# A change to a kernel

A Trainium2 kernel in raw Bass. Each change is traced through the code before it is run; then its result is given, and at the end why.

## The inputs

From the reference program:

~~~python
kernel_name = 'mk_hybrid_d2_jaxref_r4_c755e7'
~~~

The reference program's inputs, by name, type and shape:

~~~text
L0_attn_a_x: float32 [4, 1024, 256]
L0_attn_a_ln_g: float32 [256]
L0_attn_a_ln_b: float32 [256]
L0_attn_a_W_in: float32 [256, 1024]
L0_attn_a_conv_w: float32 [512, 1, 4]
L0_attn_a_conv_b: float32 [512]
L0_attn_a_W_xproj: float32 [512, 48]
L0_attn_a_W_dt: float32 [16, 512]
L0_attn_a_b_dt: float32 [512]
L0_attn_a_A_log: float32 [512, 16]
L0_attn_a_D: float32 [512]
L0_attn_a_W_out: float32 [512, 256]
L0_attn_b_w: float32 [256]
L0_attn_b_u: float32 [256]
L0_attn_b_rk: float32 [256]
L0_attn_b_rv: float32 [256]
L0_attn_b_rr: float32 [256]
L0_attn_b_crk: float32 [256]
L0_attn_b_crr: float32 [256]
L0_attn_b_Wk: float32 [256, 256]
L0_attn_b_Wv: float32 [256, 256]
L0_attn_b_Wr: float32 [256, 256]
L0_attn_b_Wck: float32 [1024, 256]
L0_attn_b_Wcv: float32 [256, 1024]
L0_attn_b_Wcr: float32 [256, 256]
L0_attn_b_ln1_g: float32 [256]
L0_attn_b_ln1_b: float32 [256]
L0_attn_b_ln2_g: float32 [256]
L0_attn_b_ln2_b: float32 [256]
L0_ffn_W_router: float32 [8, 256]
L0_ffn_b_router: float32 [8]
L0_ffn_experts_inter: float32 [8, 256, 1024]
L0_ffn_experts_out: float32 [8, 1024, 256]
L1_attn_a_A_log: float32 [256, 16]
L1_attn_a_D_param: float32 [256]
L1_attn_a_W_delta: float32 [256, 256]
L1_attn_a_b_delta: float32 [256]
L1_attn_a_W_B: float32 [256, 16]
L1_attn_a_W_C: float32 [256, 16]
L1_attn_a_W_router: float32 [256, 4]
L1_attn_a_Wg: float32 [4, 256, 512]
L1_attn_a_Wu: float32 [4, 256, 512]
L1_attn_a_Wd: float32 [4, 512, 256]
L1_attn_a_wn_exp: float32 [4, 512]
L1_attn_a_norm_w: float32 [256]
L1_attn_b_wq: float32 [256, 64]
L1_attn_b_bq: float32 [64]
L1_attn_b_wqc: float32 [64, 128]
L1_attn_b_bqc: float32 [128]
L1_attn_b_wqr: float32 [256, 128]
L1_attn_b_bqr: float32 [128]
L1_attn_b_wkv: float32 [256, 64]
L1_attn_b_bkv: float32 [64]
L1_attn_b_wkr: float32 [256, 128]
L1_attn_b_bkr: float32 [128]
L1_attn_b_wkc: float32 [64, 128]
L1_attn_b_bkc: float32 [128]
L1_attn_b_wv: float32 [64, 256]
L1_attn_b_bv: float32 [256]
L1_attn_b_wo: float32 [256, 256]
L1_attn_b_bo: float32 [256]
L1_ffn_Wr: float32 [256, 16]
L1_ffn_Wg: float32 [16, 256, 128]
L1_ffn_Wu: float32 [16, 256, 128]
L1_ffn_Wd: float32 [16, 128, 256]
L1_ffn_Sg: float32 [256, 256]
L1_ffn_Su: float32 [256, 256]
L1_ffn_Sd: float32 [256, 256]
~~~

## The kernel

This version passes the check below. Parts that the changes do not touch are left out, as marked.

~~~python
import itertools
from contextlib import ExitStack
import numpy as np
import concourse.bass as bass
from concourse import mybir
F32, BF16, I32 = mybir.dt.float32, mybir.dt.bfloat16, mybir.dt.int32
ACT, ALU, AX = mybir.ActivationFunctionType, mybir.AluOpType, mybir.AxisListType
P = 128
NB, L, D = 4, 1024, 256
T_ALL = NB * L
NT = T_ALL // P
DT = D // P
# ... lines 13 to 21 left out
    def up(self):
        self.n += 1
        return self.sem, self.step
# ... lines 25 to 43 left out
        self.V, self.S, self.G, self.T, self.Q = (
            Queue(e) for e in (nc.vector, nc.scalar, nc.gpsimd, nc.tensor, nc.sync))
# ... lines 46 to 93 left out
    def sb(self, name, shape, dt=F32):
        return self.stack.enter_context(self.K.nc.sbuf_tensor(self.tag + name, shape, dt))
    def ps(self, name, shape, dt=F32):
# ... lines 97 to 119 left out
        V, s = self.K.V, i % self.sets
# ... lines 121 to 136 left out
        V, s = self.K.V, i % self.sets
# ... lines 138 to 155 left out
        V = self.K.V
# ... lines 157 to 258 left out
        V, ns = self.K.V, self.ns
# ... lines 260 to 289 left out
        S, ns = self.K.S, self.ns
# ... lines 291 to 376 left out
    V, S, G, T, Q = K.V, K.S, K.G, K.T, K.Q
    X = K.X
# ... lines 379 to 639 left out
class Routing:
# ... lines 641 to 659 left out
        self.before = M.sb("count_before", [P, E])
# ... lines 661 to 677 left out
        S = self.K.S
# ... lines 679 to 687 left out
    def vector_route(self, made, part=0, bias=None, normalise=False):
# ... lines 689 to 691 left out
        V, e = K.V, K.V.e
# ... lines 693 to 701 left out
        then(e.tensor_reduce(red[:], p[:], AX.X, ALU.max))
        e.tensor_tensor(p[:], p[:], last(red[:], E), ALU.subtract).then_inc(*self.centred.up())
        V.wait_ge(*self.raised.at(part))
        then(e.tensor_reduce(red[:], p[:], AX.X, ALU.add))
# ... lines 706 to 709 left out
        for i in range(2):
            then(e.tensor_reduce(weight[i], a[:], AX.X, ALU.max))
            then(e.tensor_tensor(b[:], a[:], last(weight[i], E), ALU.is_equal))
            then(e.tensor_tensor(b[:], b[:], mid(self.rev[:], n), ALU.mult))
            then(e.tensor_reduce(red[:], b[:], AX.X, ALU.max))
# ... lines 715 to 728 left out
        if self.cap is None:
            then(e.tensor_scalar(self.keep[:], mid(K.iota[:, 0:n], E), float(P), None, ALU.mult))
            then(e.tensor_tensor(self.small[:], last(self.cum[:, :, n - 1], n), self.keep[:], ALU.is_gt))
            then(e.tensor_reduce(self.nt[:], self.small[:], AX.X, ALU.add))
# ... lines 733 to 735 left out
            then(e.tensor_reduce(self.ef[:], self.ej[:], AX.X, ALU.add))
# ... lines 737 to 748 left out
        for i in range(2):
            if self.cap is not None:
                then(e.tensor_tensor(b[:], oh[i][:], a[:], ALU.mult))
                then(e.tensor_reduce(red[:], b[:], AX.X, ALU.add))
# ... lines 753 to 757 left out
            then(e.tensor_reduce(fl[:], b[:], AX.X, ALU.add))
# ... lines 759 to 799 left out
        V, K = self.K.V, self.K
# ... lines 801 to 828 left out
        S, K = self.K.S, self.K
# ... lines 830 to 853 left out
        S = self.K.S
# ... lines 855 to 865 left out
        K, V, tiles = self.K, self.K.V, chunk_tiles(c)
# ... lines 867 to 881 left out
def moe0_stage(K, W):
    V, S, G, T, Q = K.V, K.S, K.G, K.T, K.Q
    E, I = 8, 1024
# ... lines 885 to 983 left out
    def tensor():
# ... lines 985 to 1010 left out
        for e in range(E):
# ... lines 1012 to 1014 left out
            for i in range(KI):
                for half, freed in ((0, relu_v), (1, relu_s)):
                    T.wait_ge(*freed.at(e * KI + i - 1))
                    for k in range(DT):
                        made = T.e.matmul(hb[half][:, 0:HALF], w_in[r][:, k, i * P:(i + 1) * P],
                                          xsT[r][:, k, half * HALF:(half + 1) * HALF], start=k == 0, stop=k == DT - 1)
# ... lines 1021 to 1051 left out
class Lane:
    def __init__(self, K, M, i):
        tile = lambda n, shape: M.sb(f"l{i}_{n}", shape)
        self.xn, self.hh = (tile(n, [P, TPC, D]) for n in ("xn", "hh"))
        self.xa, self.mx, self.pp, self.aa = (tile(n, [P, DT, 1 + CH]) for n in ("xa", "mx", "pp", "aa"))
# ... lines 1057 to 1060 left out
def rwkv_stage(K, W):
    V, S, G, T, Q = K.V, K.S, K.G, K.T, K.Q
    X = K.X
    HID = 4 * D
    KH = HID // P
    NEG = -1e38
# ... lines 1067 to 1078 left out
    carry = {n: [M.sb(f"carry_{n}{i}", [P, DT, 1]) for i in range(2)] for n in ("xa", "mx", "rr", "pp", "aa", "xb")}
# ... lines 1080 to 1093 left out
    def vector():
# ... lines 1095 to 1111 left out
        def chunk(c):
# ... lines 1113 to 1145 left out
            column("mx", b.mx, c, NEG)
            V.wait_ge(*kw)
            for d in range(DT):
                mx = own(V.e.tensor_tensor_scan(
                    b.mx[:, d, 1:], vec[:, d, WD:WD + 1].to_broadcast([P, CH]), b.kw[:, d, :],
                    b.mx[:, d, 0:1], ALU.add, ALU.max))
            V.wait_ge(*mx)
            save("mx", b.mx[:, :, CH:], c)
            V.wait_ge(*product.at(6 * c + 5))
            V.e.tensor_tensor(b.ea[:], b.mx[:, :, 0:CH], b.mx[:, :, 1:], ALU.subtract).then_inc(*step.up())
            V.e.tensor_tensor(b.eb[:], b.kw[:], b.mx[:, :, 1:], ALU.subtract).then_inc(*shifted.up())
# ... lines 1157 to 1172 left out
            V.wait_ge(*own(V.e.tensor_tensor(b.pp[:, :, 1:], b.eb[:], b.mx[:, :, 1:], ALU.add)))
# ... lines 1174 to 1210 left out
            column("xb", b.mx, c, 0.0, xb_begun)
# ... lines 1212 to 1215 left out
            save("xb", b.mx[:, :, CH:], c)
            yield
            for i, (m, to) in enumerate(((5, b.m0), (6, b.k))):
                V.wait_ge(*begun_b.at(2 * c + i))
                for k in range(DT):
                    made = V.e.scalar_tensor_tensor(to[:, k, :], b.mx[:, k, 1:], vec[:, k, m:m + 1], to[:, k, :],
# ... lines 1222 to 1244 left out
    def scalar():
# ... lines 1246 to 1248 left out
        def chunk(c):
# ... lines 1250 to 1305 left out
            for k in range(DT):
                f = next(for_turns)
                S.wait_ge(*turned_b.at(2 * c + k))
                S.e.activation(b.mx[:, k, 1:], banks[f][:], ACT.Identity,
# ... lines 1310 to 1314 left out
            for m, to in ((5, b.m0), (6, b.k)):
                for k in range(DT):
                    made = S.e.activation(to[:, k, :], b.mx[:, k, 0:CH], ACT.Copy, scale=omr[:, k, m:m + 1])
# ... lines 1318 to 1533 left out
        S, F, RING = self.K.S, self.F, self.RING
# ... lines 1535 to 1562 left out
        V, F, FK = self.K.V, self.F, self.F // P
# ... lines 1564 to 1588 left out
def ssm1_stage(K, W):
    V, S, G, T, Q = K.V, K.S, K.G, K.T, K.Q
    X, E, F, NS = K.X, 4, 512, 16
# ... lines 1592 to 1629 left out
    def vector():
# ... lines 1631 to 1648 left out
        def front(c):
# ... lines 1650 to 1653 left out
            V.e.tensor_reduce(stat[0:NS, 2:3], rows[0:NS, :], AX.X, ALU.max, apply_absolute_value=True).then_inc(*rows_read.up())
# ... lines 1655 to 1660 left out
            V.e.tensor_reduce(stat[:, 0:1], dt[r][:], AX.XY, ALU.max).then_inc(*step.up())
            yield 28
            V.wait_ge(*summed_up.at(c))
            V.e.tensor_reduce(stat[:, 1:2], sums[:], AX.X, ALU.max).then_inc(*bounded.up())
# ... lines 1665 to 1667 left out
            V.e.tensor_reduce(small[:, 0:3], bank[0:1, 0, 0:3 * P].rearrange("p (a b) -> p a b", a=3), AX.X, ALU.max).then_inc(
# ... lines 1669 to 1901 left out
    V, S, G, T, Q = K.V, K.S, K.G, K.T, K.Q
    X, E, F, FS = K.X, 16, 128, 256
# ... lines 1904 to 2100 left out
def attention_stage(K, W):
    V, S, G, T, Q = K.V, K.S, K.G, K.T, K.Q
    X = K.X
    HD, HU, DC = 16, 8, 64
    KT = L // P
# ... lines 2106 to 2119 left out
    cos, sin = M.sb("cos", [P, L]), M.sb("sin", [P, L])
# ... lines 2121 to 2124 left out
    pre = M.sb("pre_gelu", [P, L])
# ... lines 2126 to 2131 left out
    mx = M.sb("maxima", [P, KT, HU, 2])
# ... lines 2133 to 2154 left out
    scored, maxed, negated, mn_turned, max_copied, max_split = K.events(6)
# ... lines 2156 to 2159 left out
    SCORES = [(h, qt, half) for h in range(HU) for qt in range(KT) for half in range(qt // 4 + 1)]
# ... lines 2161 to 2164 left out
    def sync():
# ... lines 2166 to 2169 left out
        for to, n in ((b64, "attn_b64"), (b128, "attn_b128"), (bv, "attn_bv"), (bo, "attn_bo"), (cos, "const_cos"),
# ... lines 2171 to 2176 left out
        for u in range(n_units):
# ... lines 2178 to 2188 left out
            Q.wait_ge(*max_split.at(u))
            Q.wait_ge(*m_stacked[(u - 1) % 2].at((u - 1) // 2))
            for qt in range(KT):
                Q.e.dma_start(dram_m[:, :, qt, :].rearrange("a h t -> h a t"),
                              mP[qt * HU:(qt + 1) * HU, :, :]).then_inc(*m_staged.dma())
            Q.wait_ge(*m_staged.at(u))
            Q.e.dma_start(QS[r][ROWS:ROWS + 3, :, :], dram_m.rearrange("a h q t -> a h (q t)")).then_inc(
                *m_stacked[r].dma())
    def vector():
        V.wait_ge(*weights_here.now())
        def then(inst):
            inst.then_inc(*step.up())
            V.wait_ge(*step.now())
        for i in range(2):
            then(V.e.memset(V1[i][:], 0.0))
        for i in range(2):
            then(V.e.memset(V1[i][:, :, :, HD], 1.0))
        V.e.memset(mx[:], -1e38).then_inc(*prepared.up())
        V.wait_ge(*prepared.at(0))
        def unit_a(u):
            b, ct, r = u // DT, u % DT, u % 2
            turns = itertools.cycle(spare)
            if ct == 0:
                for c in range(b * CPB, (b + 1) * CPB):
                    combine.vector_add(c)
                    ln.vector_stats(c, X[:, chunk_tiles(c), :])
                    yield
                    V.wait_ge(*turned.at(DT * c - 1))
                    V.wait_ge(*split.at(2 * u - 1))
                    ln.vector_apply(c, X[:, chunk_tiles(c), :], xn)
                    yield
                    for k in range(DT):
                        next(turns)
                    yield
                for n in "qk":
                    for c2 in range(CPB):
                        next(turns)
                    yield
            for j, n in enumerate("qk"):
                if ct == 0:
                    for c2 in range(CPB):
                        next(turns)
                    yield
                    V.wait_ge(*act_made.at(4 * b + 2 * j + 1))
                else:
                    for i, (table, to) in enumerate(((cos, pre), (sin, full))):
                        for c2 in range(CPB):
                            cs, f = slice(c2 * CH, (c2 + 1) * CH), next(turns)
                            V.wait_ge(*rope_sum.at(8 * b + 4 * j + 2 * i + c2))
                            V.wait_ge(*rope_act.at(2 * b + j - 1))
                            V.wait_ge(*split.at(2 * u + j - 1))
                            V.e.scalar_tensor_tensor(to[:, cs], f, b128[:, 2 + 2 * j + i:3 + 2 * j + i], table[:, cs],
                                                     ALU.add, ALU.mult).then_inc(*roped.up())
                        yield
                    V.wait_ge(*roped.now())
                    V.e.tensor_tensor(pre[:], pre[:], full[:], ALU.add).then_inc(*rope_added.up())
                    yield
                    V.wait_ge(*rope_act.at(2 * b + j))
                pt = parts[n]
                V.wait_ge(*staged[n].at(u - 1))
                then(V.e.tensor_copy(pt[:, 0, :], full[:]))
                then(V.e.tensor_tensor(full[:], full[:], pt[:, 0, :], ALU.subtract))
                then(V.e.tensor_copy(pt[:, 1, :], full[:]))
                then(V.e.tensor_tensor(full[:], full[:], pt[:, 1, :], ALU.subtract))
                V.e.tensor_copy(pt[:, 2, :], full[:]).then_inc(*split.up())
                yield
            for i in range(0, KT, 4):
                f = next(turns)
                V.wait_ge(*values_sum.at(2 * u + i // 4))
                V.wait_ge(*out_turned.at(4 * (u - 2) + 3))
                for j in range(4):
                    made = V.e.tensor_tensor(
                        V1[r][:, i + j, :, 0:HD], f[:, j * P:(j + 1) * P].rearrange("p (h d) -> p h d", d=HD),
                        bv[:, ct * P:(ct + 1) * P].rearrange("p (h d) -> p h d", d=HD), ALU.add)
                made.then_inc(*value_here.up())
                yield
            for _ in range(5):
                yield
            V.wait_ge(*negated.at(u - 1))
            turns = itertools.cycle(score_banks(u))
# ... lines 2269 to 2275 stand in the diff
            V.e.tensor_reduce(mn[:], mx[:], AX.X, ALU.max, negate=True).then_inc(*negated.up())
            V.wait_ge(*mn_turned.at(u))
            V.wait_ge(*max_split.at(u - 1))
            V.e.tensor_copy(mT[:], mb[0:KT * HU, 0:P]).then_inc(*max_copied.up())
            V.wait_ge(*max_copied.at(u))
            V.wait_ge(*m_staged.at(u - 1))
            then(V.e.tensor_copy(mP[:, 0, :], mT[:]))
            then(V.e.tensor_tensor(mT[:], mT[:], mP[:, 0, :], ALU.subtract))
            then(V.e.tensor_copy(mP[:, 1, :], mT[:]))
            then(V.e.tensor_tensor(mT[:], mT[:], mP[:, 1, :], ALU.subtract))
            V.e.tensor_copy(mP[:, 2, :], mT[:]).then_inc(*max_split.up())
            yield
        def finish(u, s):
            b, ct = u // DT, u % DT
            hg, qh, kt = STEPS[s]
            g = 4 * u + 2 * hg + qh
            V.wait_ge(*out_turned.at(g))
            V.wait_ge(*normalised.at(g - 1))
            v4 = mb[:].rearrange("p (t h d) -> p t h d", t=4, h=4)
            then(V.e.reciprocal(rec[:], v4[:, :, :, HD]))
            V.wait_ge(*o_turned.at(b * KT - 1))
            h0 = (ct * HU + hg * 4) * HD
            for t in range(4):
                made = V.e.tensor_tensor(O[:, qh * 4 + t, h0:h0 + 4 * HD].rearrange("p (h d) -> p h d", h=4),
                                         v4[:, t, :, 0:HD], last(rec[:, t, :], HD), ALU.mult)
            made.then_inc(*normalised.up())
        def unit_b(u):
            b, ct = u // DT, u % DT
            for s in range(NS + 2):
                if s < NS:
                    yield
                if s >= 2 and STEPS[s - 2][2] == 4 * STEPS[s - 2][1] + 3:
                    finish(u, s - 2)
                yield
            if ct == DT - 1:
                for t in range(b * KT, (b + 1) * KT + 1):
                    if t > b * KT:
                        xt, q = X[:, t - 1, :], (t - 1) % 2
                        V.wait_ge(*projected.at(t - 1))
                        V.e.tensor_tensor(xt, xt, ob[:, q * D:(q + 1) * D], ALU.add).then_inc(*ob_read.up())
                        V.wait_ge(*ob_read.at(t - 1))
                        V.e.tensor_tensor(xt, xt, bo[:], ALU.add).then_inc(*x_done.up())
                    yield
        beside(unit_a, unit_b, n_units, len(SCORES), b_steps)
    def scalar():
        S.wait_ge(*weights_here.now())
        S.wait_ge(*prepared.at(0))
        def unit_a(u):
            b, ct = u // DT, u % DT
            turns = itertools.cycle(spare)
            if ct == 0:
                for c in range(b * CPB, (b + 1) * CPB):
                    cs = slice(c % CPB * CH, (c % CPB + 1) * CH)
                    yield
                    yield
                    for k in range(DT):
                        f = next(turns)
                        S.wait_ge(*turned.at(DT * c + k))
                        S.wait_ge(*values_sum.at(2 * u - 1))
                        S.e.activation(xT[:, k, cs], f, ACT.Copy).then_inc(*xT_made.up())
                    yield
                for j, n in enumerate("qk"):
                    for c2 in range(CPB):
                        f = next(turns)
                        S.wait_ge(*latent_sum.at(4 * b + 2 * j + c2))
                        S.wait_ge(*values_sum.at(2 * u - 1))
                        S.e.activation(latent[n][:, c2 * CH:(c2 + 1) * CH], f[0:DC, :], ACT.Gelu,
                                       bias=b64[:, j:j + 1]).then_inc(*latent_made.up())
                    yield
            for j, n in enumerate("qk"):
                if ct == 0:
                    for c2 in range(CPB):
                        f = next(turns)
                        S.wait_ge(*act_sum.at(4 * b + 2 * j + c2))
                        S.wait_ge(*turned.at(4 * b + 3))
                        if j:
                            S.wait_ge(*split.at(2 * u))
                        S.e.activation(full[:, c2 * CH:(c2 + 1) * CH], f, ACT.Gelu, bias=b128[:, j:j + 1]).then_inc(
                            *act_made.up())
                    yield
                else:
# ... lines 2357 to 2361 left out
                    S.e.activation(full[:], pre[:], ACT.Gelu).then_inc(*rope_act.up())
# ... lines 2363 to 2404 left out
    def tensor():
# ... lines 2406 to 2410 left out
        def unit_a(u):
# ... lines 2412 to 2474 left out
            for i, (h, qt, half) in enumerate(SCORES):
                f = next(turns)
                n_keys, diagonal = min(CH, (qt + 1) * P - half * CH), half == qt // 4
                T.wait_ge(*free[f])
                made = T.e.matmul(bank[f][:, 0:n_keys], QS[r][0:ROWS, h, qt * P:(qt + 1) * P],
                                  KS[r][0:ROWS, h, half * CH:half * CH + n_keys], start=True, stop=not diagonal)
                if diagonal:
                    made = T.e.matmul(bank[f][:, n_keys - P:n_keys], ident_bf[:], mask_qk[:], start=False, stop=True)
                made.then_inc(*scored.up())
                free[f] = maxed.at(len(SCORES) * u + i)
# ... lines 2485 to 2588 left out
        K.X, K.ident = sb("residual", [P, NT, D], F32), sb("identity", [P, P], F32)
        K.neghalf, K.zeros = sb("neghalf", [P, NT], F32), sb("zeros", [P, D // 2], F32)
        K.iota, K.before, K.ones_bf = (sb(n, [P, P], t) for n, t in (("iota", F32), ("before", BF16), ("ones_bf", BF16)))
# ... lines 2592 to 2608 left out
def prepare(inputs):
# ... lines 2610 to 2656 left out
    W["const_cos"] = np.ascontiguousarray(np.cos(np.concatenate([freqs, freqs], -1)).T.astype(np.float32))
# ... lines 2658 to 2677 left out
~~~

## The check

Each version is built for the chip and then run in the instruction-level simulator with its race detector on. The run must end, and the outputs must be finite and agree with the reference within bounds. A version can fail by a data race, a semaphore race, a deadlock, NaN or inf, wrong values, a read of memory that it has not written, or a refusal by the build. The simulator fills memory that was never written with NaN and refuses most reads of bytes that still belong to an earlier tile.

## Change 1, to the kernel above

~~~diff
--- before.py
+++ after.py
@@ -2269,7 +2269,10 @@
             for i, (h, qt, half) in enumerate(SCORES):
                 f, n_keys = bank[next(turns)], min(CH, (qt + 1) * P - half * CH)
                 V.wait_ge(*scored.at(len(SCORES) * u + i))
-                V.e.tensor_reduce(mx[:, qt, h, half:half + 1], f[:, 0:n_keys], AX.X, ALU.max).then_inc(*maxed.up())
+                if half == qt // 4:
+                    V.e.tensor_tensor_reduce(f[:, 0:n_keys], f[:, 0:n_keys], cos[:, 0:n_keys], 1.0, -1e38, ALU.add, ALU.max, mx[:, qt, h, half:half + 1]).then_inc(*maxed.up())
+                else:
+                    V.e.tensor_reduce(mx[:, qt, h, half:half + 1], f[:, 0:n_keys], AX.X, ALU.max).then_inc(*maxed.up())
                 yield "short"
             V.wait_ge(*maxed.now())
             V.wait_ge(*mn_turned.at(u - 1))
~~~

### Trace

1. The diff has one hunk, in `unit_a` of the attention `vector()`. For `half == qt // 4` the `tensor_reduce` becomes `tensor_tensor_reduce`: out `f[:, 0:n_keys]` (PSUM), in0 the same, in1 `cos[:, 0:n_keys]` (SBUF), scale 1.0, scalar -1e38, ops add then max, accumulator `mx[:, qt, h, half:half + 1]`. Off-diagonal halves keep the old reduction. Both arms increment `maxed` once.

2. Shapes. The first trip is h=0, qt=0, half=0: `n_keys = min(512, 128) = 128`, diagonal. For qt=3, n_keys=512. For qt=4, half 0 is off-diagonal with n_keys=min(512,640)=512, and half 1 is diagonal with 640-512=128. The last trip, qt=7 half=1, has 1024-512=512. `cos` is `[P, L]`, so `cos[:, 0:512]` is in bounds and matches `f` in all cases. Every qt has exactly one diagonal half.

3. Operand rules. Are there two tensor inputs from PSUM? Only in0 is; `cos` is SBUF. The output is PSUM, and `cos` and `mx` come from `M.sb` with its default F32. The bank is read as fp32 matmul output, so a 4-byte write is allowed. There is one SBUF tensor input, hence no pair starting in different quadrants. 512 fp32 is exactly one 2 KiB bank. The argument order reads as out, in0, in1, scale, scalar, op0, op1, accumulator; the builder's signature is not printed, a residual uncertainty.

4. Who writes `cos` before this read? The `sync()` loop names `(cos, "const_cos")` among its loads, and `vector()` opens with `V.wait_ge(*weights_here.now())`. Even at u=0, where ct=0 skips the RoPE branch, that wait stands before the first score reduction. The printed RoPE code only reads `table[:, cs]` over all partitions and writes `pre` or `full`. The load's tail lines are left out.

5. Does the new PSUM write race with TensorE? The producer runs one matmul with `stop=not diagonal`, then the mask matmul with start=False, and only the last one carries `made.then_inc(*scored.up())`. Vector waits `scored.at(len(SCORES) * u + i)`. TensorE completes matmuls in program order, so both are finished. The next writer waits `T.wait_ge(*free[f])`, where `free[f] = maxed.at(len(SCORES) * u + i)`, and `maxed` rises on completion of the new instruction. The ordering that protected a read also protects the write.

6. Does the destroyed score matter? The bank's scores feed the maximum; the next score matmul in that bank has `start=True`, which overwrites whatever Vector left. Vector writes do not change the `has_written` bits, as the Trainium skill's PSUM page states, so no accumulation group is disturbed: this one had already ended.

7. Counts: len(SCORES) = 8 * (4*1 + 4*2) = 96 increments per unit, before and after. `maxed.at(96u+i)` therefore keeps its meaning. `V.wait_ge(*maxed.now())` then covers all 96 before `V.e.tensor_reduce(mn[:], mx[:], ...)`. Slots qt<4, half=1 still hold -1e38 from the memset, since no trip names them. Reuse of `mx` in the next unit follows `V.wait_ge(*negated.at(u - 1))`.

8. Neighbours on Vector: successive instructions write different `mx` columns, and `f` was produced by TensorE under its own wait. None reads its predecessor's output. Input and output of `f` coincide exactly; a PSUM operand rules out the 2-port modes that make partial overlap dangerous.

9. Values: the accumulator is max over keys of score + cos, not of score. Is the softmax wrong? `const_cos` is `np.cos(...)`, within [-1, 1], so each diagonal maximum moves by at most 1. The seed -1e38 never wins over a live key. `mn` is one number per query and head; it is transposed, split in three into `mP`, and written to rows `ROWS:ROWS + 3` of `QS`. It is thus a per-query offset on all keys alike.

10. Does that offset cancel? `V1[..., HD]` is set to 1.0, so the product carries the sum of the same exponentials in column HD, and `finish` multiplies by `reciprocal(v4[:, :, :, HD])`. A common factor exp(delta), |delta| ≤ 1, drops out of numerator and denominator. Exponentials reach at most about e, no overflow; the sum keeps a term of at least about 1/e, so no zero divisor. Only rounding differs. The exponential's own lines are left out, but the three `QS` rows and the ones column show the structure.

11. Weighing: the riskiest access is the Vector write into `f`, closed by `free[f] = maxed.at(...)` together with the `scored` wait. The suspicious arithmetic is closed by the normalising column. What remains is the unseen builder signature and any unseen consumer of `mn`. The forecast is that the version passes.

Verdict before the run: it passes the check (chance of passing: 80 in 100).

### Result

The version passed the check.

## Why change 1 passed

A near version failed with a data race:

~~~text
RaceCondition: Single-core race (core 0)
WRITE(s12_pre_gelu) without proper synchronization with prior op WRITE(s12_pre_gelu) which is DVE instruction #3879, but this WRITE is only synchronized with DVE instructions through #3878.
[cut]
~~~

From that version to this one:

~~~diff
--- before.py
+++ after.py
@@ -2271,5 +2271,5 @@
                 V.wait_ge(*scored.at(len(SCORES) * u + i))
                 if half == qt // 4:
-                    V.e.tensor_tensor_reduce(pre[:, 0:n_keys], f[:, 0:n_keys], cos[:, 0:n_keys], 1.0, -1e38, ALU.add, ALU.max, mx[:, qt, h, half:half + 1]).then_inc(*maxed.up())
+                    V.e.tensor_tensor_reduce(f[:, 0:n_keys], f[:, 0:n_keys], cos[:, 0:n_keys], 1.0, -1e38, ALU.add, ALU.max, mx[:, qt, h, half:half + 1]).then_inc(*maxed.up())
                 else:
                     V.e.tensor_reduce(mx[:, qt, h, half:half + 1], f[:, 0:n_keys], AX.X, ALU.max).then_inc(*maxed.up())
~~~

The new output operand is where it could most easily have broken. `tensor_tensor_reduce` writes a full-width result as well as the `mx` entry, so Vector instructions that write the same bytes there need to be ordered.

With `f` as destination, each bank's reuse goes through TensorE. The Vector write raises `maxed`. TensorE then waits `T.wait_ge(*free[f])`, set by `free[f] = maxed.at(len(SCORES) * u + i)`, and its last matmul raises `scored`. Vector waits `V.wait_ge(*scored.at(len(SCORES) * u + i))` before writing that bank again. This orders TensorE against Vector, and each Vector write against the earlier one in the same bank.

The near version differs only in writing `pre[:, 0:n_keys]`. All diagonal trips then share `pre` from column 0, and the `scored` wait does not cover the latest Vector write there. The message says exactly this: a WRITE of `s12_pre_gelu` follows the WRITE of instruction #3879 while synchronized only through #3878. It does not identify the later instruction; likely it is the next diagonal trip.

The deciding rule, from the message, is that two Vector writes to the same bytes need a completion wait or an explicit drain between them, not only queue order. The values hold by the code: the cosine moves a per-query offset, which `V.e.reciprocal(rec[:], v4[:, :, :, HD])` divides out.

On a chip. No chip run of this version is shown, and a pass in the simulator leaves that open.

The trace in hindsight. Step 5 decided it: the `scored` and `free[f]` pair that guarded a read also guards the write. It spelled this out for TensorE against Vector; the order between two Vector writes of one bank follows from the same chain but was not stated, and step 8 named only `mx` columns for neighbours. That is the near version's fault class. The recount agrees: 8 * (4 + 8) = 96 scores per unit, and `n_keys` of 128, 512, 128 and 512 on the diagonal trips named.

The pass settles the builder signature left open in step 3, and the values for the check's inputs. Step 4's load completion, step 6's later bank users and step 10's exponential rest partly on left-out lines.

To carry over. When a reduction is replaced by an instruction that also writes an elementwise result, check that the new destination's previous writer, on the same engine too, is covered by a completion wait or an explicit drain. A rotating PSUM bank handed back through TensorE supplies that wait here; a shared scratch tile does not.
